# A change to a kernel

A Trainium2 kernel in raw Bass. Each change is traced through the code before it is run; then its result is given, and at the end why.

## The inputs

From the reference program:

~~~python
kernel_name = 'mk_gnn_resnorm_d4_gnn_r32_0a8a3d'
~~~

The reference program's inputs, by name, type and shape:

~~~text
x: float32 [3125, 256]
src: int32 [50000]
dst: int32 [50000]
edge_attr_10: float32 [50000, 10]
edge_attr_4: float32 [50000, 4]
L0_gnn_w_in: float32 [256, 256]
L0_gnn_b_in: float32 [256]
L0_gnn_ln1_g: float32 [2, 256]
L0_gnn_ln1_b: float32 [2, 256]
L0_gnn_ln2_g: float32 [2, 256]
L0_gnn_ln2_b: float32 [2, 256]
L0_gnn_wq: float32 [2, 256, 256]
L0_gnn_bq: float32 [2, 256]
L0_gnn_wk: float32 [2, 256, 256]
L0_gnn_bk: float32 [2, 256]
L0_gnn_wv: float32 [2, 256, 256]
L0_gnn_bv: float32 [2, 256]
L0_gnn_wo: float32 [2, 256, 256]
L0_gnn_bo: float32 [2, 256]
L0_gnn_w1: float32 [2, 256, 1024]
L0_gnn_b1: float32 [2, 1024]
L0_gnn_w2: float32 [2, 1024, 256]
L0_gnn_b2: float32 [2, 256]
L1_gnn_W: float32 [256, 64]
L1_gnn_Wl: float32 [4, 64]
L1_gnn_Wr: float32 [4, 64]
L1_gnn_b: float32 [64]
L2_gnn_W1: float32 [256, 256]
L2_gnn_b1: float32 [256]
L2_gnn_W2: float32 [256, 256]
L2_gnn_b2: float32 [256]
L2_gnn_a: float32 [1]
L3_gnn_w_00_0: float32 [64, 64]
L3_gnn_w_11_0: float32 [64, 64]
L3_gnn_w_01_1: float32 [64, 64]
L3_gnn_w_10_1: float32 [64, 64]
L3_gnn_fc_w1: float32 [10, 64]
L3_gnn_fc_w2: float32 [64, 1]
~~~

## The kernel

This version passes the check below. Parts that the changes do not touch are left out, as marked.

~~~python
import numpy as np
import concourse.bass as bass
from concourse import mybir
F = mybir.dt.float32
I = mybir.dt.int32
BF = mybir.dt.bfloat16
ALU = mybir.AluOpType
ACT = mybir.ActivationFunctionType
AX = mybir.AxisListType.X
NN = 3125
NE = 50000
W = 25
NP = W * 128
C = 391
T = 416
G = T // 4
SB = 26
# ... lines 18 to 24 left out
GATHERS = {"k0": 5, "k1": 5, "l1": 6, "l3": 3}
VRING = 8
EDGE = ("k0", "v0", "k1", "v1", "l1", "l3")
NODES = NP * NP
# ... lines 29 to 31 left out
KG = 98
# ... lines 33 to 38 left out
class Signal:
    def __init__(self, nc, name, **steps):
        self.sem = nc.alloc_semaphore(name)
        self.base, n = {}, 0
        for stage, k in steps.items():
            self.base[stage] = n
            n += k
    def __call__(self, stage, n):
        return self.sem, self.base[stage] + n
class Landed:
    def __init__(self, nc, name):
        self.sem = nc.alloc_semaphore(name)
# ... lines 51 to 68 left out
        self.eng, self.sem, self.n = eng, sem, 0
# ... lines 70 to 77 left out
def program(nc, a, out):
    V, S, P, GP, SY = nc.vector, nc.scalar, nc.tensor, nc.gpsimd, nc.sync
# ... lines 80 to 123 left out
    ident16 = misc(64, dt=BF)
    flag = misc(1, dt=I)
    B = view(o_B, L + 1)
    SC = view(o_S, T, 16)
# ... lines 128 to 132 left out
    OHT = view(o_oht, 3, 256).bitcast(BF)
    OHB16 = view(o_oh, 3, 512)[:, :, 0:256].bitcast(BF)
    bank = [nc.alloc_psum_tensor(f"bank{i}", [128, 512], F) for i in range(8)]
# ... lines 136 to 139 left out
    KEY = view(o_S + 5896, 392)
# ... lines 141 to 162 left out
    after = view(o_oh, T)
# ... lines 164 to 188 left out
    VR = view(o_big, VRING, 4, 256)
# ... lines 190 to 206 left out
    Q3 = view(o_q, W, 2, 132).bitcast(BF)
    QL = view(o_acc, W, 132).bitcast(BF)
    QWA = view(o_wv, 10, 264)
# ... lines 210 to 224 left out
    HT = view(o_acc + 2048, 8, 512)
# ... lines 226 to 264 left out
    VE = dram("VE", [G, 128, 4, 256])
    X1T = dram("X1T", [NP, 72])
    ATT = dram("ATT", [TABLE, 1])
    AT = ATT.rearrange("n o -> (n o)")[0:NODES].rearrange("(s d) -> s d", d=NP)
    AM = dram("AM", [NP, NP])
    KEYS = dram("KEYS", [KG, 512])
    ATTR = dram("ATTR", [R1, 4])
    YT = dram("YT", [NP, 512])
    def flat(t, ncol):
        return t.rearrange("(p c) k -> p (c k)", c=ncol)
    def rows_bc(ap1, n):
        return ap1.rearrange("(o n) -> o n", o=1).to_broadcast([128, n])
    def kview(ap):
        return ap.rearrange("(k p) n -> p k n", p=128)
    def col(ap1):
        return ap1.rearrange("(k p) -> p k", p=128)
    consts_made = Signal(nc, "consts_made", prep=10)
    pool_set = Signal(nc, "pool_set", prep=7)
    fc_clear = Signal(nc, "fc_clear", v1=2)
    zero_made = Signal(nc, "zero_made", prep=1)
    small_in = Signal(nc, "small_in", prep=24)
    small_out = Signal(nc, "small_out", prep=24)
    flag_made = Signal(nc, "flag_made", prep=1)
    hidden_mm = Signal(nc, "hidden_mm", v1=HIDDEN)
    hidden = Signal(nc, "hidden", v1=HIDDEN)
    radial_mm = Signal(nc, "radial_mm", v1=HIDDEN)
    attr_made = Signal(nc, "attr_made", agg1=1)
    edges_made = Signal(nc, "edges_made", rows=1, keys=1, starts=1, places=1, order=1)
    xx_clear = Signal(nc, "xx_clear", s_in=1, ffn1=1)
    bits = dict(s_in=W, qkv0=W, agg0=W, ffn0=W, qkv1=W, agg1=W, ffn1=W, l1=W, a0=W, a1=W, l3=W)
    ready = Signal(nc, "ready", **(bits | dict(s_in=0)))
    turned = Signal(nc, "turned", **bits)
    copied = Signal(nc, "copied", **bits)
    projected = Signal(nc, "projected", **(bits | dict(qkv0=3 * W, qkv1=3 * W)))
    taken = Signal(nc, "taken", **(bits | dict(qkv0=3 * W, qkv1=3 * W, l3=0)))
    q_scaled = Signal(nc, "q_scaled", qkv0=W, qkv1=W)
    self_made = Signal(nc, "self_made", qkv0=W, qkv1=W)
    q_split = Signal(nc, "q_split", qkv0=5, qkv1=5)
    scan_in = Signal(nc, "scan_in", flags=1, w0=1, w1=1)
    scan_turned = Signal(nc, "scan_turned", flags=7, w0=7, w1=7)
    scan_copied = Signal(nc, "scan_copied", flags=7, w0=7, w1=7)
    back_in = Signal(nc, "back_in", flags=1, w0=1, w1=1)
    back_turned = Signal(nc, "back_turned", flags=SB, w0=SB, w1=SB)
    back_read = Signal(nc, "back_read", flags=SB, w0=SB, w1=SB)
    index_made = Signal(nc, "index_made", prep=1, l1=1)
    exp_made = Signal(nc, "exp_made", w0=1, w1=1)
    acc_clear = Signal(nc, "acc_clear", v0=1, v1=1, l1=1, l3=1)
    stats = Signal(nc, "stats", qkv0=1, ffn0=1, qkv1=1, ffn1=1, l1=5, a0=5, l3=5)
    root = Signal(nc, "root", qkv0=1, ffn0=1, qkv1=1, ffn1=1, l1=5, a0=5, l3=5, out=5)
    stats_out = Signal(nc, "stats_out", out=5)
    gathered = Ring(nc, GATHERS)
# ... lines 316 to 325 stand in the diff
    added = Signal(nc, "added", v0=T, v1=T, l1=T, l3=T)
    v_used = Signal(nc, "v_used", agg0=W, agg1=W)
    ff_mm = Signal(nc, "ff_mm", ffn0=56, ffn1=56)
    ff_gelu = Signal(nc, "ff_gelu", ffn0=56, ffn1=56)
    x1_copied = Signal(nc, "x1_copied", l1=W)
    x1_lr = Signal(nc, "x1_lr", l1=W)
    el_made = Signal(nc, "el_made", l1=1)
    logit_mm = Signal(nc, "logit_mm", l1=G)
    logit = Signal(nc, "logit", l1=G)
    logit_exp = Signal(nc, "logit_exp", l1=G)
    elu_in = Signal(nc, "elu_in", a0=5)
    elu_exp = Signal(nc, "elu_exp", a0=5)
    left_used = Signal(nc, "left_used", h1=5 * (W - 1), h2=5 * (W - 1), h3=5 * (W - 1))
    hop_sum = Signal(nc, "hop_sum", **{h: W for h in HOPS})
    hop_out = Signal(nc, "hop_out", **{h: W for h in HOPS})
    block_turned = Signal(nc, "block_turned", h0=10 * W)
    block_copied = Signal(nc, "block_copied", h0=10 * W)
    w11_scaled = Signal(nc, "w11_scaled", l3=1)
    msg_red = Signal(nc, "msg_red", l3=G)
    normal = Signal(nc, "normal", out=5)
    keys_in, fc_in, attr_in, attr_out, attr_back, zeros_out, sw_out = (
        Landed(nc, n) for n in ("keys_in", "fc_in", "attr_in", "attr_out", "attr_back", "zeros_out", "sw_out"))
    emb_in = [Landed(nc, f"emb_in{k}") for k in range(2)]
    xe_in, xx_in, w_landed = Landed(nc, "xe_in"), Landed(nc, "xx_in"), Landed(nc, "w_landed")
    fetched = [Landed(nc, f"fetched{k}") for k in range(4)]
    tables_out = [Landed(nc, f"tables_out{k}") for k in range(2)]
    ordered = [Landed(nc, f"ordered{k}") for k in range(KS)]
    v_kept = [Landed(nc, f"v_kept{k}") for k in range(5)]
    v_read = [Landed(nc, f"v_read{k}") for k in range(VRING)]
    v_in = [Landed(nc, f"v_in{k}") for k in range(4)]
    t3_in = Landed(nc, "t3_in")
    x1_out = [Landed(nc, f"x1_out{k}") for k in range(4)]
    table_clear = Landed(nc, "table_clear")
    counted = [Landed(nc, f"counted{k}") for k in range(4)]
    left_in = [Landed(nc, f"left_in{k}") for k in range(RIGHT)]
    am_out = [Landed(nc, f"am_out{k}") for k in range(4)]
    y_out = [Landed(nc, f"y_out{k}") for k in range(4)]
    fin = Landed(nc, "fin")
    gen_in = Signal(nc, "gen_in", gen=7)
    gen_sums = Signal(nc, "gen_sums", gen=7, keys=1)
    gen_used = Signal(nc, "gen_used", gen=7)
    gen_place = Signal(nc, "gen_place", gen=2, keys=1, counts=1)
    compared = Signal(nc, "compared", gen=KG)
    krow_in = [Landed(nc, f"krow_in{k}") for k in range(3)]
    keys_out, gen_counted = Landed(nc, "keys_out"), [Landed(nc, f"gen_counted{k}") for k in range(4)]
    gen_zeros, gen_back = Landed(nc, "gen_zeros"), Landed(nc, "gen_back")
    gen_put = [Landed(nc, f"gen_put{k}") for k in range(KS)]
    W_LOADS = dict(layer0=14, ffn0=16, layer1=30, ffn1=32, l1=36, l2=41, l3=45)
    def left_read(n):
        h, part, u = n // (5 * W), n // W % 5, n % W
        if h == 0:
            return block_turned("h0", 2 * n + 2)
        return hop_sum(HOPS[h], 5 * part + 5) if u == W - 1 else left_used(HOPS[h], (W - 1) * part + u + 1)
# ... lines 379 to 385 left out
    def sync_engine():
# ... lines 387 to 408 left out
        SY.wait_ge(*edges_made("rows", 1))
# ... lines 410 to 447 left out
        with SY.If_eq(in_order, 0):
            for i in range(G):
                SY.reg_load(rt, e0.bitcast(I)[0:1, 4 * i:4 * i + 4])
                for j in range(4):
                    if fetch_mine("sp", i, j):
                        first = SY.snap(rt[j], min_val=0, max_val=R2 - 128)
                        SY.dma_start(PA[:, 4 * i + j, :], SW[bass.ds(first, 128), :]).then_inc(fetched[i % 2].sem, 16)
# ... lines 455 to 529 left out
        for h, name in enumerate(HOPS):
# ... lines 531 to 533 left out
            for part in range(5):
                for u in range(W):
                    if n >= RIGHT:
                        SY.wait_ge(*left_read(n - RIGHT))
                    SY.dma_start(LEFT[:, n % RIGHT, :],
                                 (AM if h % 2 else AT)[u * 128:(u + 1) * 128,
                                                       640 * part:640 * (part + 1)]).then_inc(left_in[n % RIGHT].sem, 16)
# ... lines 541 to 559 left out
    def pool_engine():
# ... lines 561 to 577 left out
        GP.iota(iota.bitcast(I), [[1, 128]], base=0, channel_multiplier=0).then_inc(consts_made.sem, 1)
        GP.iota(tstart.bitcast(I), [[128, T]], base=0, channel_multiplier=0).then_inc(consts_made.sem, 1)
        GP.iota(t2.bitcast(I), [[1, C]], base=0, channel_multiplier=C).then_inc(consts_made.sem, 1)
        GP.iota(pcol.bitcast(I), [[0, 1]], base=0, channel_multiplier=1).then_inc(consts_made.sem, 1)
# ... lines 582 to 584 left out
        def clear(pieces):
            for k in pieces:
                if k:
                    GP.wait_ge(*table_clear(k))
                part = every[0:NODES].rearrange("(p c) -> p c", p=128)[:, 3200 * k:3200 * (k + 1)]
                GP.dma_start(part.rearrange("p (a b) -> p a b", b=1600),
# ... lines 591 to 598 left out
        with GP.If_eq(in_order, 0):
            for i in range(G):
                GP.reg_load(rt, e0.bitcast(I)[0:1, 4 * i:4 * i + 4])
                for j in range(4):
                    if fetch_mine("pool", i, j):
                        first = GP.snap(rt[j], min_val=0, max_val=R2 - 128)
                        GP.dma_start(PA[:, 4 * i + j, :], SW[bass.ds(first, 128), :]).then_inc(fetched[2 + i % 2].sem, 16)
# ... lines 606 to 609 left out
        def scatter(targets, source, index, cols, sems, done):
            for c in cols:
# ... lines 612 to 615 left out
                GP.indirect_dma_start(
                    out=targets[k], out_offset=bass.IndirectOffsetOnAxis(ap=index[:, c:c + 1], axis=0),
# ... lines 618 to 622 left out
        with GP.If_ne(unsorted, 0):
# ... lines 624 to 627 left out
            for c in range(C):
                k = c % KS
                GP.wait_ge(*gen_put[k](len(range(k, C, KS)) + len(range(k, c, KS))))
                GP.indirect_dma_start(
                    out=tg2[k], out_offset=bass.IndirectOffsetOnAxis(ap=posi[:, c:c + 1], axis=0),
# ... lines 633 to 635 left out
            for g in range(KG):
# ... lines 637 to 639 left out
                for k in range(4):
                    c = g + KG * k
                    if c < C:
                        GP.indirect_dma_start(
                            out=ATT, out_offset=bass.IndirectOffsetOnAxis(ap=ALONE[:, c:c + 1], axis=0),
# ... lines 645 to 647 left out
        def gather(name, i, table, width, idx, ring_o):
            n = GATHERS[name]
            ring = view(ring_o, n, 4, width)
            for k in range(4):
                GP.indirect_dma_start(
                    out=ring[:, i % n, k, :], out_offset=None, in_=table,
                    in_offset=bass.IndirectOffsetOnAxis(ap=idx[:, 4 * i + k:4 * i + k + 1], axis=0)
                ).then_inc(gathered.sem(name, i), 16)
        GP.wait_ge(*index_made("prep", 1))
        for l in LAYERS:
# ... lines 658 to 666 left out
            if l == 0:
                GP.wait_ge(*zeros_out(4))
                GP.wait_ge(*edges_made("order", 1))
                for c in range(C):
# ... lines 671 to 673 left out
                    GP.indirect_dma_start(
                        out=tg3[k], out_offset=bass.IndirectOffsetOnAxis(ap=poss[:, c:c + 1], axis=0),
                        in_=code[:, c:c + 2], in_offset=None, bounds_check=R2 + 127,
                        compute_op=ALU.add).then_inc(ordered[k].sem, 16)
            else:
                GP.wait_ge(*edges_made("places", 1))
                GP.wait_ge(*table_clear(PIECES + 1))
                for g in range(KG):
                    for k in range(4):
                        c = g + KG * k
                        if c < C:
                            if g:
                                GP.wait_ge(*counted[k](g))
                            GP.indirect_dma_start(
                                out=ATT, out_offset=bass.IndirectOffsetOnAxis(ap=PLACE[:, c:c + 1], axis=0),
# ... lines 689 to 699 left out
        for c in range(T):
            GP.indirect_dma_start(
                out=PA[:, c, 2:6], out_offset=None, in_=ATTR,
                in_offset=bass.IndirectOffsetOnAxis(ap=PA[:, c, 0:1].bitcast(I), axis=0), bounds_check=R1 - 1,
# ... lines 704 to 712 left out
    def vector_engine():
# ... lines 714 to 727 left out
        d.then(V.tensor_copy(ident16, ident))
# ... lines 729 to 737 left out
        V.wait_ge(*edges_made("rows", 1))
# ... lines 739 to 919 left out
        def load_and_project(l):
# ... lines 921 to 927 left out
            def split(w0, w1_):
                q_ = QWA[:, w0 % 10:w0 % 10 + 5, :]
                V.wait_ge(*self_made(name, w1_))
                d.then(V.tensor_copy(Q3[:, w0:w1_, 0, :], q_))
                d.then(V.tensor_tensor(q_, q_, Q3[:, w0:w1_, 0, :], ALU.subtract))
                d.then(V.tensor_copy(Q3[:, w0:w1_, 1, :], q_))
                V.tensor_tensor(QL[:, w0:w1_, :], q_, Q3[:, w0:w1_, 1, :], ALU.subtract).then_inc(q_split.sem, 1)
            def finish(w):
# ... lines 936 to 939 left out
                for k, bb in enumerate((bq, bk_, bv)):
# ... lines 941 to 1006 left out
        def add_to_windows(name, i, width, wi, banks):
            ws = windows_of(V, regs, wi, i)
            for k in range(4):
# ... lines 1010 to 1015 left out
                dst = ACC[:, bass.ds(ws[k], 1), 0:width]
# ... lines 1017 to 1023 left out
                ask(V.tensor_tensor_scan(dv, st, sp, NEG, ALU.add, ALU.max))
                d.then(V.tensor_copy(rowE, bank[4][0:1, 0:128]))
                row = rowAb if back else rowA
                hb = "p (b h) -> p b h"
                re_, rr_, rc_ = rowE.rearrange(hb, h=8), row.rearrange(hb, h=8), rowC.rearrange(hb, h=8)
                hx = rowH.rearrange("p (k h b) -> p k h b", k=3, h=8)
                d.then(V.tensor_copy(hx[:, 0], rr_.rearrange("p b h -> p h b")))
                d.then(V.memset(hx[:, 0, :, 15:16] if back else hx[:, 0, :, 0:1], NEG))
                d.then(V.tensor_copy(hx[:, 1], re_.rearrange("p b h -> p h b")))
                f_ = [rowH[:, k * 128:(k + 1) * 128] for k in range(3)]
                if back:
                    f_ = [x[:, ::-1] for x in f_]
                d.then(V.tensor_tensor_scan(f_[2], f_[0], f_[1], NEG, ALU.add, ALU.max))
                hv = hx[:, 2].rearrange("p h b -> p b h")
                if back:
                    d.then(V.tensor_copy(rc_[:, 0:15], hv[:, 1:16]))
                    ask(V.memset(rc_[:, 15:16], NEG))
                else:
                    d.then(V.tensor_copy(rc_[:, 1:16], hv[:, 0:15]))
                    ask(V.memset(rc_[:, 0:1], NEG))
                d.then(V.tensor_copy(ccol, bank[4][:, 256:257]))
                d.then(V.tensor_tensor_scan(dv, st, sp, ccol, ALU.add, ALU.max))
        def source_place(i):
            b = i // 4
            d.settle()
            if i == 0:
                d.mark(V.memset(posw, 0.0))
            if b == W:
                if i == 4 * W:
                    padded_rows(poss, posw, kw, tw, twi, float(R2)).then_inc(edges_made.sem, 1)
                    V.wait_ge(*edges_made("order", 1))
            elif i % 4 == 0:
                d.mark(V.tensor_scalar(of_bucket, kw, float(b), None, ALU.is_equal))
            elif i % 4 == 1:
                d.mark(V.tensor_tensor_scan(rank, of_bucket, of_bucket, 0.0, ALU.add, ALU.max))
            elif i % 4 == 2:
                d.mark(V.scalar_tensor_tensor(rank, rank, offw[:, b:b + 1], of_bucket, ALU.add, ALU.mult))
            else:
                d.mark(V.tensor_tensor(posw, posw, rank, ALU.add))
        for l in LAYERS:
            if l == 1:
                load_and_project(1)
            name = f"k{l}"
            def k_onehot(i):
                if i >= 3:
                    V.wait_ge(*onehot_mm(name, i - 2))
                make_onehot(name, i, OHB16[:, i % 3, :], locd)
            if l == 1:
                V.wait_ge(*summed("v0", G))
            for i in range(3):
                k_onehot(i)
# ... lines 1075 to 1086 stand in the diff
                    k_onehot(i + 3)
                if l == 0:
# ... lines 1089 to 1095 stand in the diff
            V.tensor_tensor(FB, FB, BB, ALU.max).then_inc(back_in.sem, 1)
            for j in range(SB):
                V.wait_ge(*back_turned(wn, j + 1))
                s_ = SC.rearrange("p (b j) k -> p j b k", j=SB)[:, j]
                pv = bank[j % 4][:, 0:128].rearrange("p (b h) -> p b h", h=8)
                d.mark(V.tensor_tensor(s_[:, :, 0:8], s_[:, :, 0:8], pv, ALU.subtract))
                V.tensor_tensor(s_[:, :, 8:16], s_[:, :, 8:16], pv, ALU.subtract).then_inc(back_read.sem, 1)
            V.wait_ge(*exp_made(wn, 1))
            d.mark(V.tensor_tensor(SC[:, :, 8:16], SC[:, :, 8:16], FL.unsqueeze(2).to_broadcast([128, T, 8]), ALU.mult))
            d.settle()
            if l == 1:
                V.memset(fc1[0:20, :], 0.0).then_inc(fc_clear.sem, 1)
                V.memset(fc2, 0.0).then_inc(fc_clear.sem, 1)
            V.memset(ACC, 0.0).then_inc(acc_clear.sem, 1)
            V.wait_ge(*acc_clear(name, 1))
            def v_onehot(i):
                if i >= 3:
                    V.wait_ge(*summed(name, i - 2))
                make_onehot(name, i, OH[:, i % 3, :], locd)
            v_onehot(0)
            for it in range(G + 1):
                if it < G:
                    V.wait_ge(*v_read[it % VRING](l * len(range(it % VRING, G, VRING)) + it // VRING + 1))
                    if it >= 2:
                        V.wait_ge(*summed(name, it - 1))
                    rows = VR[:, it % VRING]
                    if it < 2:
                        d.mark(V.memset(WV4[it][:, :, 272:273], 1.0))
                    V.tensor_tensor(WV4[it % 2][:, :, 0:256].rearrange("p k (h d) -> p k h d", d=32),
                                    rows.rearrange("p k (h d) -> p k h d", d=32),
                                    SC[:, 4 * it:4 * it + 4, 0:8].unsqueeze(3).to_broadcast([128, 4, 8, 32]),
                                    ALU.mult).then_inc(weighed.sem, 1)
                if it >= 1:
                    add_to_windows(name, it - 1, 273, wd_i, v_banks(l, it - 1))
                if it + 1 < G:
                    v_onehot(it + 1)
            V.wait_ge(*added(name, T))
            if l == 1:
                cst = float(1.0 / np.sqrt(128.0) * 1.679177 / 8.0 / 4.0)
                V.wait_ge(*radial_mm("v1", HIDDEN))
                d.then(V.tensor_scalar(rr, bank[7][:, 0:C], cst, None, ALU.mult))
                V.wait_ge(*attr_in(1))
                V.tensor_tensor(at4, at4, rr.unsqueeze(2).to_broadcast([128, C, 4]), ALU.mult).then_inc(attr_made.sem, 1)
            name = f"agg{l}"
            hd = "p (h d) -> p h d"
            d.mark(V.tensor_scalar(IN_DEG, ACC[:, :, 272], 1.0, None, ALU.max))
            d.then(V.tensor_tensor(RZ, ACC[:, :, 256:264], ACC[:, :, 264:272], ALU.add))
            d.mark(V.reciprocal(IN_DEG, IN_DEG))
            d.then(V.tensor_scalar(RZ, RZ, 1e-30, None, ALU.max))
            d.then(V.reciprocal(RZ, RZ))
            d.then(V.tensor_tensor(H, H, bo.unsqueeze(1).to_broadcast([128, W, 256]), ALU.add))
# ... lines 1147 to 1190 left out
        def norm_windows(name, part):
            ws_ = range(5 * part, 5 * part + 5)
# ... lines 1193 to 1201 left out
            V.wait_ge(*rt_(name, part + 1))
# ... lines 1203 to 1224 left out
        def end0(part):
            hs = H[:, 5 * part:5 * part + 5]
            d.then(V.tensor_tensor(hs, hs, XX1[:, 5 * part:5 * part + 5], ALU.add))
            yield from norm_windows("l1", part)
# ... lines 1229 to 1269 left out
        for it in range(G + 4):
            i = it - 1
            if 0 <= i < G:
                rows = view(o_ring, 6, 4, 72)[:, i % 6]
# ... lines 1274 to 1280 left out
                d.then(V.tensor_tensor(z3, z3, rows[:, :, 64:68], ALU.add))
                V.scalar_tensor_tensor(z, z, 0.2, z, ALU.mult, ALU.max).then_inc(logit.sem, 1)
            i = it - 2
            if 0 <= i < G:
                rows = view(o_ring, 6, 4, 72)[:, i % 6]
# ... lines 1286 to 1291 left out
                for k in range(4):
                    ins = V.tensor_tensor(WV4[i % 2][:, k, 0:256].rearrange("p (h d) -> p h d", h=4),
                                          rows[:, k, 0:64].unsqueeze(1).to_broadcast([128, 4, 64]),
# ... lines 1295 to 1307 left out
        def end1(part):
            w0, w1_ = 5 * part, 5 * part + 5
            t = TA[:, part % 2]
# ... lines 1311 to 1323 left out
            V.wait_ge(*elu_exp("a0", part + 1))
            d.then(V.scalar_tensor_tensor(H[:, w0:w1_], t, -1.0, H[:, w0:w1_], ALU.add, ALU.add))
            yield from norm_windows("a0", part)
# ... lines 1327 to 1340 left out
        def end2(part, r):
            w0, w1_ = 5 * part, 5 * part + 5
# ... lines 1343 to 1346 left out
            ins = prelu(hx, PT[:, part % 2])
            if r == 0:
                ins.then_inc(ready.sem, 5)
            else:
                d.then(ins)
                d.then(V.tensor_tensor(H[:, w0:w1_], H[:, w0:w1_], hx, ALU.add))
                yield from norm_windows("l3", part)
# ... lines 1354 to 1356 left out
        for r in range(2):
# ... lines 1358 to 1364 left out
            get = Ahead(lambda part, r=r: end2(part, r))
# ... lines 1366 to 1401 left out
        for part in range(5):
            w0, w1_ = 5 * part, 5 * part + 5
# ... lines 1404 to 1407 left out
            for _ in norm_windows("out", part):
                pass
    def scalar_engine():
        def copy_turned(name, w, cols):
            S.wait_ge(*turned(name, w + 1))
            if w >= 2:
                S.wait_ge(*projected(name, w - 1))
            S.activation(XT[:, w % 2, 0:cols], bank[w % 2][:, 0:cols], ACT.Copy).then_inc(copied.sem, 1)
        S.wait_ge(*xx_clear("s_in", 1))
        S.dma_start(XX[:, 6:24, :], a["x"][768:3072, :].rearrange("(w p) f -> p w f", p=128)).then_inc(xx_in.sem, 16)
        S.dma_start(XX[0:NN - 3072, 24, :], a["x"][3072:NN, :]).then_inc(xx_in.sem, 16)
        for w in range(W):
            copy_turned("s_in", w, 256)
        def roots(name, part, st_=None):
            S.wait_ge(*(st_ or stats)(name, part + 1))
            w0, w1_ = (0, W) if name[:3] in ("qkv", "ffn") else (5 * part, 5 * part + 5)
            S.activation(RS[:, w0:w1_], MS.rearrange("p (w k) -> p w k", k=2)[:, w0:w1_, 1], ACT.Sqrt,
                         bias=EP).then_inc(root.sem, 1)
        def load_and_project(l):
            name = f"qkv{l}"
            scale = float(1.0 / np.sqrt(32.0))
            roots(name, 0)
            S.wait_ge(*w_landed(W_LOADS[f"layer{l}"]))
            for w in range(W + 1):
                if w < W:
                    S.wait_ge(*turned(name, w + 1))
                    if w >= 2:
                        S.wait_ge(*projected(name, 3 * (w - 2) + 3))
                    for k in range(2):
                        ins = S.activation(XT[:, w % 2, k * 128:(k + 1) * 128], bank[w % 2][:, k * 128:(k + 1) * 128],
                                           ACT.Identity, scale=gb[:, 0, k:k + 1], bias=gb[:, 1, k:k + 1])
                    ins.then_inc(copied.sem, 1)
                if w >= 1:
                    u = w - 1
                    o = OUTB[:, u % 2, :]
                    S.wait_ge(*taken(name, 3 * u + 1))
                    if u // 5 >= 2:
                        S.wait_ge(*q_split(name, u // 5 - 1))
                    S.activation(QWA[:, u % 10, 0:256], o[:, 0:256], ACT.Copy, scale=scale).then_inc(q_scaled.sem, 1)
                    if l == 0:
                        S.wait_ge(*self_made(name, u + 1))
                        S.dma_start(KVT[u * 128:(u + 1) * 128, :], o[:, 256:768]).then_inc(tables_out[u % 2].sem, 16)
        def copy_scan(name, dst):
            for g in range(7):
                q = 4 * g
                n = min(4, SB - q)
                S.wait_ge(*scan_turned(name, g + 1))
                S.activation(dst[:, q * 128:(q + n) * 128], bank[g % 4][:, 0:n * 128], ACT.Copy).then_inc(scan_copied.sem, 1)
        def copy_onehot(name, i):
            S.wait_ge(*onehot_mm(name, i + 1))
            if i >= 3:
# ... lines 1459 to 1465 stand in the diff
        for l in LAYERS:
            if l == 1:
# ... lines 1468 to 1480 stand in the diff
            name = f"v{l}"
            S.wait_ge(*acc_clear(name, 1))
            S.wait_ge(*v_kept[4]((l + 1) * len(range(4, G, 5))))
            for i in range(G):
                if i >= 2:
                    S.wait_ge(*summed(name, i - 1))
                S.activation(WV4[i % 2][:, :, 256:272], SC[:, 4 * i:4 * i + 4, :], ACT.Copy).then_inc(weights_in.sem, 1)
                if l == 1 and i < HIDDEN:
                    S.wait_ge(*hidden_mm("v1", i + 1))
                    if i >= 3:
                        S.wait_ge(*radial_mm("v1", i - 2))
                    S.activation(hid[:, i % 3, :], bank[6][:, 256 * (i % 2):256 * (i % 2) + 256], ACT.Silu,
                                 scale=float(np.float32(1) / np.float32(np.sqrt(10.0)))).then_inc(hidden.sem, 1)
            for w in range(W):
                copy_turned(f"agg{l}", w, 256)
            name = f"ffn{l}"
            roots(name, 0)
            def copy_normed(gr):
                for w in range(gr * 4, min(gr * 4 + 4, W)):
                    S.wait_ge(*turned(name, w + 1))
                    for k in range(2):
                        ins = S.activation(XT4[:, gr % 2, k, (w % 4) * 128:(w % 4) * 128 + 128],
                                           bank[w % 2][:, k * 128:(k + 1) * 128], ACT.Identity,
                                           scale=gb[:, 2, k:k + 1], bias=gb[:, 3, k:k + 1])
                    ins.then_inc(copied.sem, 1)
            copy_normed(0)
            for gr in range(7):
                n = len(range(gr * 4, min(gr * 4 + 4, W))) * 128
                for j in range(8):
                    S.wait_ge(*ff_mm(name, 8 * gr + j + 1))
                    if gr:
                        S.wait_ge(*projected(name, 4 * gr))
                    S.activation(HT[:, j, 0:n], bank[2 + j % 4][:, 0:n], ACT.Gelu, bias=b1c[:, j:j + 1]).then_inc(ff_gelu.sem, 1)
                if gr < 6:
                    copy_normed(gr + 1)
        def steps(name, at_root, w):
            if w == 0:
                if name == "a0":
                    elu(0)
                roots(name, 0)
            if name == "a0" and w % 5 == 1 and w // 5 + 1 < 5:
                elu(w // 5 + 1)
            if w % 5 == at_root and w // 5 + 1 < 5:
                roots(name, w // 5 + 1)
        def elu(part):
            S.wait_ge(*elu_in("a0", part + 1))
            t = TA[:, part % 2]
            S.activation(t, t, ACT.Exp).then_inc(elu_exp.sem, 1)
        for w in range(W):
            if w == 1:
                S.wait_ge(*index_made("l1", 1))
# ... lines 1532 to 1536 left out
        copy_onehot("l1", 0)
        for it in range(G + 4):
            if it + 1 < G:
                copy_onehot("l1", it + 1)
# ... lines 1541 to 1548 left out
            if 0 <= i < G:
# ... lines 1550 to 1552 left out
                S.activation(WV4[i % 2][:, :, 256:260], E4[:, i % 3, :].rearrange("p (k h) -> p k h", h=4),
                             ACT.Copy).then_inc(weights_in.sem, 1)
        for r in range(2):
# ... lines 1556 to 1563 left out
            if r == 0:
                for n in range(10 * W):
# ... lines 1566 to 1569 left out
                    S.activation(AMT[:, n % 4, 0:nb, :], bank[5 + n % 3][:, 0:128 * nb].rearrange("p (b s) -> p b s", s=128),
                                 ACT.Copy).then_inc(block_copied.sem, 1)
# ... lines 1572 to 1574 left out
        for w in range(W + 1):
            if w < W:
# ... lines 1577 to 1580 left out
                S.activation(XT3[0:64, w % 2, :], bank[w % 2][0:64, :], ACT.Copy).then_inc(copied.sem, 1)
            if w >= 1:
# ... lines 1583 to 1586 left out
                S.activation(YB[:, u % 4, :], bank[2 + u % 2][:, :], ACT.Copy).then_inc(y_copied.sem, 1)
        S.wait_ge(*acc_clear("l3", 1))
        S.wait_ge(*attr_back(T))
        for i in range(G):
# ... lines 1591 to 1596 left out
            for k in range(4):
                S.activation(MSG[:, j, k, :].rearrange("p (m o) -> p m o", m=4), r_[:, k, :, 0, :], ACT.Copy,
                             scale=cc[:, k, 0:1])
            for k in (2, 3):
                for m_ in range(3):
                    ins = S.activation(M1[:, j, k, m_ * 64:(m_ + 1) * 64], r_[:, k, 0, 1, :], ACT.Copy,
                                       scale=cc[:, k, 1 + m_:2 + m_])
            ins.then_inc(weights_in.sem, 1)
        for part in range(5):
            roots("out", part, stats_out)
    def v_banks(l, i):
        return [(4 * i + k) % (6 if l else 8) for k in range(4)]
    def x1_copy(w):
# ... lines 1610 to 1612 left out
        S.activation(X1c[0:64, w % 4, :], bank[2 + w % 2][0:64, 128:256], ACT.Copy).then_inc(x1_copied.sem, 1)
    def table_copy(r, w):
        S.wait_ge(*projected(f"a{r}", w + 1))
        S.activation(XS[:, w, :], bank[2 + w % 2][:, 0:256], ACT.Copy).then_inc(taken.sem, 1)
    def blocks(n):
        part, u = n // 2 // W, n // 2 % W
        return 5 * part + 3 * (n % 2), 3 - n % 2, u
    def tensor_engine():
# ... lines 1621 to 1629 left out
        def window_starts(shift):
# ... lines 1631 to 1634 left out
            mm = P.matmul(bank[4][:, 0:T], ones[0:24, :], after[0:24, :], start=True, stop=True)
            if shift:
                mm = P.matmul(bank[3][:, 0:T], shifts[0:24, :], after[0:24, :], start=True, stop=True)
            mm.then_inc(small_out.sem, 1)
# ... lines 1639 to 1642 left out
        with P.If_ne(unsorted, 0):
            for k, b0 in enumerate([*range(0, 128, 25), 0]):
# ... lines 1645 to 1652 left out
            for k in range(4):
                mm = P.transpose(bank[5][0:KG, 128 * k:128 * (k + 1)], KEY[:, KG * k:KG * (k + 1)], ident)
            mm.then_inc(gen_sums.sem, 1)
        P.end_ifs()
        def proj(xt, wt, cols, b_):
            for k in range(2):
                mm = P.matmul(b_[:, 0:cols], xt[:, k * 128:(k + 1) * 128], wt[:, k, :], start=(k == 0), stop=(k == 1))
            return mm
        def turn(name, w, src, b_):
            for k in range(2):
                mm = P.transpose(b_[:, k * 128:(k + 1) * 128], src[:, k * 128:(k + 1) * 128], ident)
            mm.then_inc(turned.sem, 1)
# ... lines 1665 to 1678 left out
        def load_and_project(l):
# ... lines 1680 to 1685 left out
            for w in range(W + 1):
                if w >= 1:
                    u = w - 1
                    P.wait_ge(*copied(name, u + 1))
                    for k, wt in enumerate((wq, wk, wv)):
# ... lines 1691 to 1698 left out
        def to_scan(name, src):
            P.wait_ge(*scan_in(name, 1))
            for g in range(7):
# ... lines 1702 to 1705 left out
                for k in range(n):
                    mm = P.transpose(bank[g % 4][:, k * 128:(k + 1) * 128], src[:, (q + k) * 128:(q + k + 1) * 128], ident)
                mm.then_inc(scan_turned.sem, 1)
# ... lines 1709 to 1713 left out
                P.transpose(bank[j % 4][:, 0:128], src[:, j * 128:(j + 1) * 128], ident).then_inc(back_turned.sem, 1)
        P.wait_ge(*taken("s_in", W))
        answer()
        P.matmul(bank[3][:, 0:25], tri, cnt[:, 0:25], start=True, stop=True)
        P.matmul(bank[4][:, 0:25], ones, cnt[:, 0:25], start=True, stop=True).then_inc(small_out.sem, 1)
        window_starts(False)
        load_and_project(0)
        to_scan("flags", view(o_S, L))
        P.wait_ge(*scan_copied("flags", 7))
        P.matmul(bank[4][:, 0:1], sh_f, DS[:, L - 1:L], start=True, stop=True).then_inc(small_out.sem, 1)
        answer()
        P.matmul(bank[4][:, 0:1], sh_b, B[:, 0:1], start=True, stop=True).then_inc(small_out.sem, 1)
        from_scan("flags", B)
        P.transpose(bank[4][0:1, 0:128], anyf, ident)
        P.transpose(bank[4][0:1, 128:256], anyb, ident).then_inc(small_out.sem, 1)
        regs = [P.alloc_register(f"w{j}_pe") for j in range(4)]
        def turn_onehot(name, i, src, idn):
            P.wait_ge(*onehot(name, i + 1))
            if i >= 2:
                P.wait_ge(*onehot_t(name, i - 1))
            for k in range(4):
                o_, i_ = bank[i % 2][:, k * 128:(k + 1) * 128], src[:, k * 128:(k + 1) * 128]
                mm = P.matmul(o_, i_, idn, start=True, stop=True) if idn is ident16 else P.transpose(o_, i_, idn)
            mm.then_inc(onehot_mm.sem, 1)
        def add_up(name, i, oh, rhs, banks):
            P.wait_ge(*onehot(name, i + 1))
            for k in range(4):
                before = 4 * i + k - (6 if name == "v1" else 8)
                if before >= 0:
                    P.wait_ge(*added(name, before + 1))
                r = rhs(k)
                mm = P.matmul(bank[banks[k]][:, 0:r.shape[-1]], oh[:, k * 128:(k + 1) * 128], r,
                              start=True, stop=True)
            mm.then_inc(summed.sem, 1)
        def radial(i):
            if i < HIDDEN:
                if i >= 2:
                    P.wait_ge(*hidden("v1", i - 1))
                P.wait_ge(*emb_in[(i // 6) % 2](i // 12 + 1))
                P.matmul(bank[6][:, 256 * (i % 2):256 * (i % 2) + 256], fc1[0:20, :],
                         emb[(i // 6) % 2][0:20, (i % 6) * 256:(i % 6) * 256 + 256],
                         start=True, stop=True).then_inc(hidden_mm.sem, 1)
            if 1 <= i <= HIDDEN:
                P.wait_ge(*hidden("v1", i))
                for k in range(2):
                    c_ = 4 * (i - 1) + 2 * k
                    mm = P.matmul(bank[7][:, c_:c_ + 2], hid[:, (i - 1) % 3, k * 128:k * 128 + 128], fc2, start=True, stop=True)
                mm.then_inc(radial_mm.sem, 1)
        for l in LAYERS:
            if l == 1:
# ... lines 1764 to 1785 stand in the diff
                end = BB[:, 0:1] if back else FB[:, L - 1:L]
                P.transpose(bank[4][0:1, 0:128], end, ident).then_inc(small_out.sem, 1)
                answer()
                P.matmul(bank[4][:, 256:257], rowC, ones[0:1, 0:1], start=True, stop=True).then_inc(small_out.sem, 1)
            from_scan(f"w{l}", FB)
            name = f"v{l}"
            P.wait_ge(*acc_clear(name, 1))
            if l == 1:
                P.wait_ge(*fc_in(4))
            for i in range(G):
                P.wait_ge(*weighed(name, i + 1))
                P.wait_ge(*weights_in(name, i + 1))
                add_up(name, i, OH[:, i % 3, :], lambda k: WV4[i % 2][:, k, 0:273], v_banks(l, i))
                if l == 1:
                    radial(i)
            if l == 1:
                radial(G)
            name = f"agg{l}"
            P.wait_ge(*added(f"v{l}", T))
            for w in range(W + 1):
                if w >= 1:
                    u = w - 1
                    P.wait_ge(*copied(name, u + 1))
                    if u >= 2:
                        P.wait_ge(*taken(name, u - 1))
                    proj(XT[:, u % 2, :], wo, 256, bank[2 + u % 2]).then_inc(projected.sem, 1)
                if w < W:
                    P.wait_ge(*ready(name, w + 1))
                    if w >= 2:
                        P.wait_ge(*copied(name, w - 1))
                    turn(name, w, XN[:, w % 2, :], bank[w % 2])
            P.wait_ge(*taken(name, W))
            name = f"ffn{l}"
            P.wait_ge(*w_landed(W_LOADS[name]))
            def turn_normed(gr):
                for w in range(gr * 4, min(gr * 4 + 4, W)):
                    P.wait_ge(*ready(name, w + 1))
                    if w >= 2:
                        P.wait_ge(*copied(name, w - 1))
                    turn(name, w, XN8[:, w % 8, :], bank[w % 2])
            turn_normed(0)
            for gr in range(7):
                ws_ = range(gr * 4, min(gr * 4 + 4, W))
                n = len(ws_) * 128
                P.wait_ge(*copied(name, ws_[-1] + 1))
                for j in range(8):
                    if 8 * gr + j >= 4:
                        P.wait_ge(*ff_gelu(name, 8 * gr + j - 3))
                    for k in range(2):
                        mm = P.matmul(bank[2 + j % 4][:, 0:n], w1[:, k, j * 128:(j + 1) * 128], XT4[:, gr % 2, k, 0:n],
                                      start=(k == 0), stop=(k == 1))
                    mm.then_inc(ff_mm.sem, 1)
                if gr < 6:
                    turn_normed(gr + 1)
                for w in ws_:
                    if w >= 2:
                        P.wait_ge(*taken(name, w - 1))
                    for j in range(8):
                        P.wait_ge(*ff_gelu(name, 8 * gr + j + 1))
                        mm = P.matmul(bank[6 + w % 2][:, 0:256], HT[:, j, (w % 4) * 128:(w % 4) * 128 + 128], w2[:, j, :],
                                      start=(j == 0), stop=(j == 7))
                    mm.then_inc(projected.sem, 1)
        P.wait_ge(*w_landed(W_LOADS["l1"]))
        P.wait_ge(*taken("ffn1", W))
        def x1_project(w):
# ... lines 1851 to 1856 left out
            for k in range(2):
                mm = P.matmul(bkk[0:64, 128:256], W1_[:, k, :], xt[:, k * 128:(k + 1) * 128], start=(k == 0), stop=(k == 1))
            mm.then_inc(projected.sem, 1)
# ... lines 1860 to 1871 left out
        turn_onehot("l1", 0, OH8[:, 0, :], ident)
        for it in range(G + 4):
            if it + 1 < G:
                turn_onehot("l1", it + 1, OH8[:, (it + 1) % 8, :], ident)
            i = it
            if i < G:
                ws = windows_of(P, regs, ws_i, i)
# ... lines 1879 to 1881 left out
                for k in range(4):
                    mm = P.matmul(bank[2 + i % 2][:, 12 * k:12 * k + 12], OHT[:, i % 3, k * 128:(k + 1) * 128],
                                  EL3[:, bass.ds(ws[k], 1), :, :], start=True, stop=True)
                mm.then_inc(logit_mm.sem, 1)
            i = it - 3
            if 0 <= i < G:
                P.wait_ge(*weighed("l1", i + 1))
                P.wait_ge(*weights_in("l1", i + 1))
                for k in range(4):
                    if i >= 1:
                        P.wait_ge(*added("l1", 4 * (i - 1) + k + 1))
                    mm = P.matmul(bank[4 + k][:, 0:261], OH8[:, i % 8, k * 128:(k + 1) * 128], WV4[i % 2][:, k, 0:261],
                                  start=True, stop=True)
                    if k % 2:
                        mm.then_inc(summed.sem, 1)
        def hop(h):
# ... lines 1898 to 1901 left out
            for part in range(5):
                for u in range(W):
                    left = LEFT[:, n % RIGHT, :]
                    P.wait_ge(*left_in[n % RIGHT](n // RIGHT + 1))
                    for j in range(5):
                        if u == 0 and part:
                            P.wait_ge(*hop_out(name, 5 * part - 4 + j))
                        mm = P.matmul(bank[j][:, 0:256], left[:, 128 * j:128 * (j + 1)], right[:, u, :],
                                      start=(u == 0), stop=(u == W - 1))
                        if u == W - 1:
                            mm.then_inc(hop_sum.sem, 1)
                        elif h and j == 4:
                            mm.then_inc(left_used.sem, 1)
                    if h == 0:
                        for t in (2 * n, 2 * n + 1):
# ... lines 1917 to 1919 left out
                            for k in range(nb):
                                c = 128 * (b0 - 5 * part + k)
                                mm = P.transpose(bank[5 + t % 3][:, 128 * k:128 * (k + 1)], left[:, c:c + 128], ident)
                            mm.then_inc(block_turned.sem, 1)
# ... lines 1924 to 1945 left out
        for w in range(W + 1):
            if w < W:
# ... lines 1948 to 1950 left out
                for k in range(4):
                    src = H[:, w, 0:64] if k == 0 else H[:, w, 64:256].rearrange("p (i m) -> p m i", m=3)[:, k - 1]
                    mm = P.transpose(bank[w % 2][0:64, k * 128:(k + 1) * 128], src, ident)
                mm.then_inc(turned.sem, 1)
            if w >= 1:
# ... lines 1956 to 1959 left out
                for k in range(4):
                    mm = P.matmul(bank[2 + u % 2][:, k * 128:(k + 1) * 128], XT3[0:64, u % 2, k * 128:(k + 1) * 128],
                                  (W0 if k == 0 else W1c)[0:64, :], start=True, stop=True)
                mm.then_inc(projected.sem, 1)
        P.wait_ge(*acc_clear("l3", 1))
        P.wait_ge(*y_copied("l3", W))
        for i in range(G):
# ... lines 1967 to 1970 left out
            for k in range(4):
                b_ = bank[4 * j + k]
# ... lines 1973 to 1975 left out
                P.matmul(b_[:, 0:256], o_, MSG[:, j, k, :], start=True, stop=False, skip_group_check=True)
                P.matmul(b_[:, 64:256], o_, M1[:, j, k, :], start=False, stop=False, skip_group_check=True)
                mm = P.matmul(b_[:, 0:64], o_, M3[:, j, k, :], start=False, stop=True, skip_group_check=True)
            mm.then_inc(summed.sem, 1)
# ... lines 1980 to 2017 left out
~~~

## The check

Each version is built for the chip and then run in the instruction-level simulator with its race detector on. The run must end, and the outputs must be finite and agree with the reference within bounds. A version can fail by a data race, a semaphore race, a deadlock, NaN or inf, wrong values, a read of memory that it has not written, or a refusal by the build. The simulator fills memory that was never written with NaN and refuses most reads of bytes that still belong to an earlier tile.

## Change 1, to the kernel above

~~~diff
--- before.py
+++ after.py
@@ -316,10 +316,10 @@
     onehot = Signal(nc, "onehot", **{k: G for k in EDGE})
     onehot_mm = Signal(nc, "onehot_mm", k0=G, k1=G, l1=G)
     onehot_t = Signal(nc, "onehot_t", k0=G, k1=G, l1=G)
-    q_edge = Signal(nc, "q_edge", k0=2 * G, k1=2 * G)
-    qk = Signal(nc, "qk", k0=T, k1=T)
+    q_edge = Signal(nc, "q_edge", k0=G, k1=G)
+    qk = Signal(nc, "qk", k0=2 * G, k1=2 * G)
     scored = Signal(nc, "scored", k0=G, k1=G)
-    self_edge = Signal(nc, "self_edge", k0=T, k1=T)
+    self_edge = Signal(nc, "self_edge", k0=G, k1=G)
     weighed = Signal(nc, "weighed", v0=G, v1=G, l1=G, l3=G)
     weights_in = Signal(nc, "weights_in", v0=G, v1=G, l1=G, l3=G)
     summed = Signal(nc, "summed", v0=G, v1=G, l1=2 * G, l3=G)
@@ -1075,12 +1075,12 @@
             for i in range(G):
                 rows = KV[:, i % 5, :, 0:256]
                 V.wait_ge(*gathered(name, i))
-                for k in range(4):
-                    if k % 2 == 0:
-                        V.wait_ge(*q_edge(name, 2 * i + k // 2 + 1))
-                    V.tensor_tensor(rows[:, k, :], rows[:, k, :], bank[2 + (4 * i + k) % 6][:, 0:256],
+                V.wait_ge(*q_edge(name, i + 1))
+                for h in range(2):
+                    two = rows[:, 2 * h:2 * h + 2, :]
+                    V.tensor_tensor(two, two, bank[2 + (2 * i + h) % 4].rearrange("p (k f) -> p k f", k=2),
                                     ALU.mult).then_inc(qk.sem, 1)
-                V.wait_ge(*qk(name, 4 * i + 4))
+                V.wait_ge(*qk(name, 2 * i + 2))
                 V.tensor_reduce(SC[:, 4 * i:4 * i + 4, 0:8], rows.rearrange("p k (h d) -> p k h d", d=32), AX,
                                 ALU.add).then_inc(scored.sem, 1)
                 if i + 3 < G:
@@ -1089,7 +1089,7 @@
                     source_place(i)
             wn, name = f"w{l}", f"v{l}"
             V.wait_ge(*scored(f"k{l}", G))
-            V.wait_ge(*self_edge(f"k{l}", T))
+            V.wait_ge(*self_edge(f"k{l}", G))
             V.tensor_tensor(SP8, blocked(SC[:, :, 0:8]), blocked(SC[:, :, 8:16]), ALU.max).then_inc(scan_in.sem, 1)
             V.wait_ge(*scan_copied(wn, 7))
             segment_max()
@@ -1459,7 +1459,7 @@
                 if name == "l1":
                     S.wait_ge(*logit_mm(name, i - 2))
                 else:
-                    S.wait_ge(*q_edge(name, 2 * (i - 2)))
+                    S.wait_ge(*q_edge(name, i - 2))
             S.activation(OHT[:, i % 3, :], bank[i % 2][:, :], ACT.Copy).then_inc(onehot_t.sem, 1)
         load_and_project(0)
         copy_scan("flags", DS)
@@ -1468,13 +1468,14 @@
                 load_and_project(1)
             name = f"k{l}"
             copy_onehot(name, 0)
+            copy_onehot(name, 1)
             for i in range(G):
-                if i + 1 < G:
-                    copy_onehot(name, i + 1)
-                for k in range(4):
-                    S.wait_ge(*qk(name, 4 * i + k + 1))
-                    S.activation(SC[:, 4 * i + k, 8:16], bank[2 + (4 * i + k) % 6][:, 256:264],
-                                 ACT.Copy).then_inc(self_edge.sem, 1)
+                if i + 2 < G:
+                    copy_onehot(name, i + 2)
+                S.wait_ge(*q_edge(name, i + 1))
+                S.activation(SC[:, 4 * i:4 * i + 4, 8:16],
+                             bank[6 + i % 2][:, 0:32].rearrange("p (k h) -> p k h", k=4),
+                             ACT.Copy).then_inc(self_edge.sem, 1)
             copy_scan(f"w{l}", SPs)
             S.wait_ge(*back_read(f"w{l}", SB))
             S.activation(SC, SC, ACT.Exp).then_inc(exp_made.sem, 1)
@@ -1764,22 +1765,28 @@
                 load_and_project(1)
             name = f"k{l}"
             P.wait_ge(*q_split(f"qkv{l}", 5))
-            turn_onehot(name, 0, OHB16[:, 0, :], ident16)
+            for i in range(2):
+                turn_onehot(name, i, OHB16[:, i, :], ident16)
             for i in range(G):
-                if i + 1 < G:
-                    turn_onehot(name, i + 1, OHB16[:, (i + 1) % 3, :], ident16)
+                if i + 2 < G:
+                    turn_onehot(name, i + 2, OHB16[:, (i + 2) % 3, :], ident16)
                 ws = windows_of(P, regs, wd_i, i)
                 P.wait_ge(*onehot_t(name, i + 1))
+                if i >= 2:
+                    P.wait_ge(*self_edge(name, i - 1))
                 for k in range(4):
-                    b_ = bank[2 + (4 * i + k) % 6]
-                    if 4 * i + k >= 6:
-                        P.wait_ge(*self_edge(name, 4 * i + k - 5))
+                    pair = 2 * i + k // 2
+                    if k % 2 == 0 and pair >= 4:
+                        P.wait_ge(*qk(name, pair - 3))
                     lhs = OHT[:, i % 3, k * 128:(k + 1) * 128]
-                    P.matmul(b_[:, 0:264], lhs, Q3[:, bass.ds(ws[k], 1), 0, :], start=True, stop=False)
-                    P.matmul(b_[:, 0:264], lhs, Q3[:, bass.ds(ws[k], 1), 1, :], start=False, stop=False)
-                    mm = P.matmul(b_[:, 0:264], lhs, QL[:, bass.ds(ws[k], 1), :], start=False, stop=True)
-                    if k % 2:
-                        mm.then_inc(q_edge.sem, 1)
+                    q_ = bank[2 + pair % 4][:, 256 * (k % 2):256 * (k % 2) + 256]
+                    s_ = bank[6 + i % 2][:, 8 * k:8 * k + 8]
+                    w_ = bass.ds(ws[k], 1)
+                    for n, part in enumerate((Q3[:, w_, 0, :], Q3[:, w_, 1, :], QL[:, w_, :])):
+                        P.matmul(q_, lhs, part[:, :, 0:256], start=(n == 0), stop=(n == 2), skip_group_check=True)
+                    for n, part in enumerate((Q3[:, w_, 0, :], Q3[:, w_, 1, :], QL[:, w_, :])):
+                        mm = P.matmul(s_, lhs, part[:, :, 256:264], start=(n == 0), stop=(n == 2), skip_group_check=True)
+                mm.then_inc(q_edge.sem, 1)
             to_scan(f"w{l}", view(o_q, L))
             for back in range(2):
                 answer()
~~~

### Trace

**Step 1. Hunks in order.**
- Signals: `q_edge` becomes G per layer (was 2G), `qk` 2G (was T), `self_edge` G (was T). G = 104, T = 416.
- Vector k loop: one wait on `q_edge` per trip and two multiplies over `[128,2,256]`. They read banks 2..5 and write the `KV` slot `i % 5`. The `qk` wait is `2i+2`.
- Vector after the loop: `self_edge(..., G)`.
- Scalar `copy_onehot`: the guard of the `OHT` slot becomes `q_edge(name, i - 2)`.
- Scalar k loop: one-hot copies run two ahead, and one copy of 32 columns from bank `6 + i % 2` goes to `SC[..., 8:16]`.
- Tensor k loop: turns run two ahead. Scores go to halves of bank `2 + pair % 4`, self terms to bank `6 + i % 2`, and there is one `q_edge` increment per trip.

**Step 2. Signal totals.** Tensor increments `q_edge` once per trip, 104. Vector increments `qk` twice, 208 = 2G. Scalar increments `self_edge` once, 104. The base of k1 is therefore 104, 208 and 104, equal to what k0 produces. Each semaphore has one incrementing engine. Every printed use has the new scale: the three Vector waits, `copy_onehot`, the wait in the Scalar k loop and the Tensor waits. Pool's guards of the `KV` ring are in lines left out, so they are not judged.

**Step 3. Score banks.** The pairs of trip i are 2i and 2i+1. Trip 0 uses banks 2 and 3, trip 1 banks 4 and 5, trip 2 (pairs 4, 5) banks 2 and 3 again. The wait is `qk(name, pair - 3)`: pair 4 waits for count 1, the end of the multiply on pair 0, and pair 5 waits for count 2, pair 1. Trip 50 has pairs 100 and 101 and waits for 97 and 98, which complete pairs 96 and 97 in the same banks 2 and 3. Trip 103 has pairs 206 and 207 in banks 4 and 5 and waits for 203 and 204, which are pairs 202 and 203. Could Tensor write the second half of a bank while Vector reads the first? Vector waits on `q_edge(name, i + 1)`, attached to the last matmul of the trip. By the Trainium skill's TensorE page matmuls complete in program order, so all 24 have landed. This closes.

**Step 4. Self banks.** Trip 0 uses bank 6, trip 1 bank 7, trip 2 bank 6 after `self_edge(name, 1)`. Trip 103 uses bank 7 after `self_edge(102)`, the copy of trip 101. Scalar reads bank `6 + i % 2` only after `q_edge(i+1)`. Scalar no longer waits on `qk`. Does it now collide with Vector in a bank? Vector reads banks 2..5 only, and Scalar reads 0, 1, 6 and 7. No bank has two readers, so the removed wait has nothing left to guard in PSUM.

**Step 5. Accumulation bits.** The `start=True` matmul for k = 1 clears the bits of the whole bank that holds the finished k = 0 half. The Trainium skill's PSUM page states that only bits are cleared and data stays, and that an open group is what gets damaged. For k = 0 the three `q_` matmuls end with n == 2 before three `s_` matmuls in another bank; k = 1 starts only then. No group is open when another starts in its bank. The same holds for the four 8-column groups in bank 6 or 7. Each group's second and third matmuls find their bits set and add. The values stand.

**Step 6. Shapes and columns.** `Q3` is `[128,25,2,264]` in bf16, so `Q3[:, w_, 0, :]` is `[128,1,264]`, and its slices are `[128,1,256]` and `[128,1,8]`. `QL[:, w_, :]` has the same form. `q_` ends at column 256 or 512, inside the 512 fp32 of a bank. The self slice starts 512 bytes in, element-aligned. `s_` for k = 3 is columns 24..31, and Scalar reads `0:32` as `[128,4,8]` into `[128,4,8]`. Vector's `two` is `[128,2,256]` and the bank view is `[128,2,256]`; half h holds k = 2h and 2h+1, matching rows `2h:2h+2`. Only one input is in PSUM. The call `bank[...].rearrange` acts on the tensor without `[:]`; the language gives rearrange on tensors as well as slices, although no other printed line does this on a bank. It leaves a small build doubt.

**Step 7. One-hot turns.** Tensor does turns 0 and 1, then turn i+2 in trip i. Turn 2 writes bank 0 after `onehot_t(1)`, the copy of turn 0. Turn 3 writes bank 1 after `onehot_t(2)`. Turn 103 is in trip 101 and waits for `onehot_t(102)`, the copy of turn 101. The source slot: Vector's `k_onehot(i + 3)` waits `onehot_mm(i + 1)`, so turn i has read slot `i % 3`. Both close.

**Step 8. The `OHT` slots.** Copy i+2 writes slot `(i+2) % 3`, last read by the matmuls of trip i-1. Its guard is `q_edge(name, i)`, which completes trip i-1. For copy 3 at Scalar trip 1 the guard is count 1, and trip 0 read slot 0. For copy 103 it is count 101, trip 100, slot 1; 103 % 3 is also 1. Copies 0, 1 and 2 are first fills of the layer; k1's come long after k0's reads.

**Step 9. Is there a cycle?** Tensor trip i needs `onehot(i+3)`. Vector produces it in trip i-1 after `q_edge(i)`, which Tensor raised in trip i-1; trip 0 takes it from the three preloaded one-hots. Tensor also needs `onehot_t(i+1)`, for turn i+2 and for its matmuls. Scalar makes copy i in trip i-2 after `onehot_mm(i+1)` (turn i, issued in Tensor trip i-2) and `q_edge(i-2)`, older still. Then `self_edge(i-1)` comes from Scalar trip i-2 after `q_edge(i-1)`, raised in Tensor trip i-2. In trip 2, `qk(1)` needs `q_edge(1)` and a gather. At the tail, trips 102 and 103 make no turn and Scalar makes no copy. All waits point backward, so no cycle appears on the printed lines.

**Step 10. The `SC` writes without `qk`.** Scalar writes columns 8:16 while Vector's reduce writes 0:8, disjoint bytes. Could the earlier write at trip 0 overtake an older use of the `o_S` region? `q_edge(1)` comes after Vector's one-hots, themselves after the earlier scan work in Vector's program, and Tensor's reads of `view(o_S, L)` precede it in Tensor's order. The view `KEY` inside that region is printed in use only in the earlier unsorted branch. The placement of some names is left out, but none printed uses that region during the loop.

**Step 11. In-place multiply and reduce.** Both multiplies increment `qk`, and `V.wait_ge(*qk(name, 2 * i + 2))` precedes the reduce, 2 at trip 0 and 208 at trip 103. The Vector write-then-read is fenced by a semaphore.

**Step 12. After the loop.** `to_scan` reuses banks 0..3 and waits `scan_in`, raised after `scored(G)` and `self_edge(G)`. Scored implies every bank 2..5 read is finished. Vector's overwrite of the `o_q` region and the later clear of `ACC`, which shares `o_acc` with `QL`, both follow `q_edge(G)`, raised after the last `QL` matmul. The v loop's use of banks 6 and 7 follows `acc_clear`, after `self_edge(G)`. Before the loop, banks 2..7 were also the first six unguarded tiles of the old code, so no new bank enters unprotected; `q_split(..., 5)` still precedes them.

**Step 13. Weighing.** No certain fault was found. The riskiest new access is the rewrite of a score bank that holds two tiles, closed by `P.wait_ge(*qk(name, pair - 3))` together with the single `q_edge` on the last matmul. Remaining doubt lies in unseen users of the rescaled signals and in the rearrange on a bare bank tensor. The forecast is that the version passes.

Verdict before the run: it passes the check (chance of passing: 86 in 100).

### Result

The version passed the check. It also gave the right result on a Trainium2 chip.

## Why change 1 passed

A near version failed with a data race:

~~~text
PsumBankConflict: PSUM bank conflict (core 0): PE WRITE(bank7) and the earlier Activation READ(bank7) both use PSUM bank 7, partitions 0-31, and nothing orders them: the earlier instruction is Activation instruction #139 and engine PE is only synchronized with Activation instructions through #137.
Prior Instruction I-51768 : ACT Activation wait:S[q_edge]>=1 out=[dt.float32@arena_set+10448:[[53200, 128], [16, 4], [1, 8]]] in=[dt.float32@bank7_set:[[512, 128], [1, 32]], 0, 1, 0] func=ActivationFunctionType.Copy  update:S[self_edge]++1
[cut]
~~~

From that version to this one:

~~~diff
--- before.py
+++ after.py
@@ -1079,5 +1079,5 @@
                 for h in range(2):
                     two = rows[:, 2 * h:2 * h + 2, :]
-                    V.tensor_tensor(two, two, bank[2 + (2 * i + h) % 5].rearrange("p (k f) -> p k f", k=2),
+                    V.tensor_tensor(two, two, bank[2 + (2 * i + h) % 4].rearrange("p (k f) -> p k f", k=2),
                                     ALU.mult).then_inc(qk.sem, 1)
                 V.wait_ge(*qk(name, 2 * i + 2))
@@ -1475,5 +1475,5 @@
                 S.wait_ge(*q_edge(name, i + 1))
                 S.activation(SC[:, 4 * i:4 * i + 4, 8:16],
-                             bank[7][:, 32 * (i % 16):32 * (i % 16) + 32].rearrange("p (k h) -> p k h", k=4),
+                             bank[6 + i % 2][:, 0:32].rearrange("p (k h) -> p k h", k=4),
                              ACT.Copy).then_inc(self_edge.sem, 1)
             copy_scan(f"w{l}", SPs)
@@ -1773,13 +1773,13 @@
                 ws = windows_of(P, regs, wd_i, i)
                 P.wait_ge(*onehot_t(name, i + 1))
-                if i >= 16:
-                    P.wait_ge(*self_edge(name, i - 15))
+                if i >= 2:
+                    P.wait_ge(*self_edge(name, i - 1))
                 for k in range(4):
                     pair = 2 * i + k // 2
-                    if k % 2 == 0 and pair >= 5:
-                        P.wait_ge(*qk(name, pair - 4))
+                    if k % 2 == 0 and pair >= 4:
+                        P.wait_ge(*qk(name, pair - 3))
                     lhs = OHT[:, i % 3, k * 128:(k + 1) * 128]
-                    q_ = bank[2 + pair % 5][:, 256 * (k % 2):256 * (k % 2) + 256]
-                    s_ = bank[7][:, 32 * (i % 16) + 8 * k:32 * (i % 16) + 8 * k + 8]
+                    q_ = bank[2 + pair % 4][:, 256 * (k % 2):256 * (k % 2) + 256]
+                    s_ = bank[6 + i % 2][:, 8 * k:8 * k + 8]
                     w_ = bass.ds(ws[k], 1)
                     for n, part in enumerate((Q3[:, w_, 0, :], Q3[:, w_, 1, :], QL[:, w_, :])):
~~~

The easiest place to break is the PSUM bank that takes the self terms. Scalar copies `bank[6 + i % 2][:, 0:32]` while Tensor goes on to the next trip. Tensor returns to that bank two trips later, and `P.wait_ge(*self_edge(name, i - 1))` under `if i >= 2` orders it after the copy of trip i-2. Trip 2 waits for count 1, trip 103 for count 102.

The near version put all self terms in bank 7, in sixteen 32-column slots, and waited only from trip 16 with `self_edge(name, i - 15)`. The columns are disjoint, but the bank is one. The message shows it: Scalar's read of bank 7 columns 0..31 after `q_edge` >= 1 is trip 0, and a Tensor write to bank 7 has no order after it; that write is likely trip 1's. The rule comes from the message and from the Trainium skill's PSUM page: two engines must not touch one bank and quadrant at once, even at disjoint columns.

The score banks keep the same rule. A bank holds one pair, and `qk(name, pair - 3)` orders its rewrite after Vector's multiply of pair-4. Both halves are finished before `q_edge` lets Vector read.

The trace in hindsight. The forecast was right. Steps 3 and 4 decided it: they set each bank's rewrite against the last reader's semaphore, and the near version's message confirms that this is the deciding place. Recounted: pairs 4, 100, 206 wait for 1, 97, 203; self waits are 1 and 102; totals are 104, 208 and 104.

Step 9 holds at "`onehot(i+3)`. Vector produces it in trip i-1": the turn of i+2 waits for count i+3, which is one-hot i+2, and Vector's trip i-1 does make that one. 

The pass settles the doubts about `rearrange` on a bare bank and about unseen users of the rescaled signals in the simulator; the chip run gave the right result. Steps 2 and 10 leaned partly on left-out lines.

To carry over. When a change moves PSUM tiles or loosens their waits, check for each bank, not for each column range, that every engine's last access is ordered before another engine's next one.
